# A change to a kernel

A Trainium2 kernel in raw Bass. Each change is traced through the code before it is run; then its result is given, and at the end why.

## The kernel

This version passes the check below. Parts that the changes do not touch are left out, as marked.

~~~python
# ... lines 1 to 4 stand in the diff
F32 = mybir.dt.float32
BF16 = mybir.dt.bfloat16
I32 = mybir.dt.int32
ALU = mybir.AluOpType
ACT = mybir.ActivationFunctionType
AX_X = mybir.AxisListType.X
P = 128
B, T, D = 32, 256, 128
PAIRS = B // 2
TOK = 2 * T
TILES = TOK // P
EPS = 1e-5
H, G, HD = 16, 4, 8
QB = 8
NB = T // QB
KROWS = G * HD
# ... lines 21 to 25 left out
GROUPS = 4
# ... lines 27 to 29 left out
ALL_GROUPS = GROUPS * PAIRS
# ... lines 31 to 34 left out
NE, NG, TOPK, TOPG, ROUTE_SCALE = 16, 4, 4, 2, 2.5
# ... lines 36 to 41 left out
BATCHES = 32
HB = 6
XSLOTS = 3
# ... lines 45 to 52 stand in the diff
    ("wo_x", (P, G * D)), ("e_near", (SQ * HD, SUBS * T)), ("e_far", (SQ * HD, SUBS * T)), ("wg_t", (P, NE)), ("w1_t", (P, NE * P)),
    ("w3_t", (P, NE * P)), ("w2_t", (P, NE * P)), ("b1_r", (1, NE * P)), ("b3_c", (P, NE)), ("b2_r", (WROWS, D)),
    ("one_of", (BPARTS, BPARTS)), ("c_t", (P, 2 * B)), ("wmod", (P, 2 * 6 * D)), ("win_t", (P, 2 * DI)),
# ... lines 56 to 58 left out
    ("ident", (P, P)), ("mask_d", (P, G * QB)), ("sel_r", (P, P)), ("tie", (P, NG * NG)), ("sel_d", (P, 2 * 32)),
]
def build(nc, dram, out, q_rows, w_rows_d, dt_rows, bc_rows):
    ctx = ExitStack()
    with ctx:
        def sb(name, shape, dt=F32):
            return ctx.enter_context(nc.sbuf_tensor(name, shape, dt))
        def sem(name):
            return ctx.enter_context(nc.semaphore(name))
        bank = [ctx.enter_context(nc.psum_tensor(f"bank{k}", [P, 512], F32)) for k in range(8)]
# ... lines 69 to 92 left out
        tie = sb("tie", [P, NG * NG])
        mod = sb("mod", [P, 12, B])
        zero64 = sb("zero64", [P, NE])
# ... lines 96 to 135 left out
        work = sb("work", [P, HB * TOK + RING * 2 * TOK])
        def cut(lo, n):
            return work[:, lo:lo + n]
# ... lines 139 to 142 left out
        hb = [cut(k * TOK, TOK) for k in range(HB)]
        ring = [cut((HB + 2 * k) * TOK, 2 * TOK).rearrange("p (r t) -> p r t", r=2) for k in range(RING)]
        conv_s, conv_t = step[:, 0, :], step[:, 2, :]
# ... lines 146 to 163 stand in the diff
                        rstd=sb("rstd_" + name, [P, TILES]), nw=sb("nw_" + name, [P, TILES]), xn=xn,
                        s_st=sem(name + "_st"), s_mv=sem(name + "_mv"), s_nw=sem(name + "_nw"), s_rstd=sem(name + "_rstd"),
                        s_xn=sem(name + "_xn"), s_tr=sem(name + "_tr"), s_h=s_done)
# ... lines 167 to 201 left out
        a_s, a_max, a_exp, a_t, a_tc, a_pv, a_ao, a_inv, a_dg, a_r, a_on = (
            sem("a_" + n) for n in ("s", "max", "exp", "t", "tc", "pv", "ao", "inv", "dg", "r", "on"))
        a_wo, a_y, a_back, a_res = (sem("a_" + n) for n in ("wo", "y", "back", "res"))
        m_logit, m_exp, m_ch, m_wt, m_cp, m_out = (sem("m_" + n) for n in ("logit", "exp", "ch", "wt", "cp", "out"))
        m_in = [sem(f"m_in{k}") for k in range(WB)]
        m_g, m_t, m_a, m_u, m_b, m_p, m_w2 = (sem("m_" + n) for n in ("g", "t", "a", "u", "b", "p", "w2"))
# ... lines 208 to 214 left out
        s_in = [sem(f"s_in{k}") for k in range(RING)]
        s_da, s_dbx, s_h, s_hc, s_y, s_g, s_yv = (sem("s_" + n) for n in ("da", "dbx", "h", "hc", "y", "g", "yv"))
# ... lines 217 to 223 left out
        def tile(ap, t):
            return ap[:, t * P:(t + 1) * P]
        def tokens(ap):
# ... lines 227 to 261 stand in the diff
        LAST_AT = {
            1: dict(
                m_store_sync=187, s_rows_sync=345, s_rows_in_sync=[348, 352, 351, 354],
                s_store_sync=[340, 345], f_store_sync=527, a_back_tensor=150, m_weights_tensor=186,
                m_back_tensor=276, s_turned_tensor=293, s_in_x_tensor=[298, 317],
                s_step_tensor=[330, 331], s_rows_tensor=335, s_in_z_tensor=[398, 412],
                f_out_tensor=494, f_back_tensor=507, f_turned_tensor=519, f_mix_tensor=523,
                f_end_tensor=528, b_norm_scalar=157, b_turned_scalar=159, m_weights_scalar=188,
# ... lines 270 to 277 stand in the diff
                f_root_gpsimd=500,
            ),
            2: dict(
                s_rows_sync=354, s_rows_in_sync=[361, 365, 365, 368], s_store_sync=[347, 354],
                a_back_tensor=150, b_turned_tensor=159, m_weights_tensor=177, m_back_tensor=309,
                s_turned_tensor=311, s_in_x_tensor=[328, 334], s_step_tensor=[344, 345],
                s_rows_tensor=349, s_in_z_tensor=[393, 395], f_out_tensor=504, f_back_tensor=505,
                f_turned_tensor=519, f_mix_tensor=520, f_end_tensor=528, b_turned_scalar=159,
                m_weights_scalar=179, m_end_scalar=299, s_norm_scalar=313, s_turned_scalar=319,
                s_conv_scalar=[331, 339], s_step_scalar=[346, 347], s_rows_scalar=353,
                s_z_scalar=[393, 396], f_out_scalar=508, f_turned_scalar=521, f_norm_scalar=519,
                f_mix_scalar=525, a_end_vector=151, m_end_vector=305, s_stats_vector=306,
                s_conv_vector=[[329, 329, 330, 330], [335, 336, 338, 340]], s_silu_vector=[332,
                340], s_step_vector=[345, 355], s_zgate_vector=[390, 398], s_end_vector=[442, 498],
                f_res_vector=508, f_stats_vector=508, f_end_vector=526, s_root_gpsimd=307,
# ... lines 293 to 301 stand in the diff
            ),
        }
# ... lines 304 to 307 left out
        FREE_LAG = dict(
            m_gate_tensor=1, m_up_tensor=2, m_down_tensor=8, m_tanh_scalar=2, m_up_vector=3,
            m_silu_vector=2, m_weigh_gpsimd=4, m_fetch_sync=-3,
# ... lines 311 to 338 left out
        def ups_before(st):
            lag = EXPERT + AT["m_up_tensor"]
            return max(0, min(FREE, (st - 1 - lag) // EVERY + 1))
# ... lines 342 to 354 left out
        def gap(at):
            return -((EXPERT + AT["m_gate_tensor"] - 1 - at) // EVERY)
        GAP = dict(back=gap(AT["m_back_tensor"]), turned=gap(AT["s_turned_tensor"]), x=[gap(at) for at in AT["s_in_x_tensor"]],
                   step=gap(AT["s_step_tensor"][1]), rows=gap(AT["s_rows_tensor"]), out=gap(AT["f_out_tensor"]),
                   z=[gap(at) for at in AT["s_in_z_tensor"]])
# ... lines 360 to 363 left out
        def batch_due(name, st):
            p, rest = divmod(st - SCAN - AT[name], STEPS)
            if rest in BATCH_AT and 0 <= p < PAIRS - len(LAST_AT):
                return p, BATCH_AT.index(rest)
            return next(((p, at.index(st - LATE_LAG[name])) for p, at in LATE_AT.items() if st - LATE_LAG[name] in at), None)
        def groups_valued(st):
            return max(0, min(ALL_GROUPS, (st - 1 - AT["a_values_tensor"]) // GROUP_STEPS + 1))
        def ln_stats_vector(dve, L, x, p):
            if p:
                dve.wait_ge(L["s_xn"], p)
            for t in range(TILES):
                last = nc.vector.bn_stats(L["st"][:, t, :], x[:, t, :])
            last.then_inc(L["s_st"], 1)
            dve.wait_ge(L["s_st"], p + 1)
            for t in range(TILES):
# ... lines 379 to 406 stand in the diff
                last = nc.scalar.activation(L["xn"][:, t, :], x[:, t, :], ACT.Identity, bias=L["nw"][:, t:t + 1],
                                            scale=L["rstd"][:, t:t + 1])
            last.then_inc(L["s_xn"], 1)
        def ln_tensor(pe, L, dst, p):
            pe.wait_ge(L["s_xn"], p + 1)
            for t in range(TILES):
                last = nc.tensor.transpose(tile(dst, t), L["xn"][:, t, :], ident[:, :])
            last.then_inc(L["s_tr"], 1)
        def ln_out_scalar(act, L, p, shift, scale, src, h):
            act.wait_ge(L["s_tr"], p + 1)
# ... lines 417 to 419 left out
            last.then_inc(L["s_h"], 1)
# ... lines 421 to 428 left out
        def a_turned_tensor(pe, p, st):
            if groups_valued(st):
                pe.wait_ge(a_on, groups_valued(st))
# ... lines 432 to 473 left out
        def a_store_sync(sp, p):
# ... lines 475 to 480 left out
        def a_scatter_sync(sp, p, b, k, j):
# ... lines 482 to 486 left out
            for r in range(2):
                t0 = b * T + r * (T // 2) + SQ * Q_SUBS * k
                rows = q_rows[t0:t0 + SQ * Q_SUBS, :]
                lo = 64 * r + KROWS + HD * j
                sp.dma_start(q_all[lo:lo + HD, subs, H * j:H * (j + 1)],
                             rows.rearrange("(x a) (d h) -> a d x h", a=SQ, h=H)[j]).then_inc(qa_in[Q_PIECES * b + k], 16)
                own = q_all[64 * r + HD * j:64 * r + HD * (j + 1), subs, :].rearrange("p x (a h) -> p (x a) h", h=H)
                heads = slice(j * (H // G), (j + 1) * (H // G))
                sp.dma_start(own[:, :, heads],
                             rows.rearrange("t (d h) -> d t h", h=H)[:, :, heads]).then_inc(qg_in[Q_PIECES * b + k], 16)
        def a_spread_sync(sp, p, b, q):
# ... lines 498 to 501 left out
            for r in range(2):
                sp.dma_start(ke_k[r][:, q * KE_SUBS:(q + 1) * KE_SUBS, :],
                             half(k_t[p % 2], b).unsqueeze(1).broadcast_to([KROWS, KE_SUBS, T])).then_inc(ke_in[q], 16)
# ... lines 505 to 519 stand in the diff
                        x = x0 + 2 * k + h
                        last = nc.tensor.matmul(bank[r][64 * h:64 * h + 64, k * T:(k + 1) * T], q_all[64 * r:64 * r + QROWS, x, :],
                                                ke_q[r][:, x, :], start=True, stop=True)
                    if k:
                        last.then_inc(a_s, 1)
        def a_max_vector(dve, n):
            c = n % CHUNKS
            dve.wait_ge(a_s, n + 1)
            nc.vector.tensor_reduce(nmax[:, 2 * c:2 * c + 2], bank[n % 2][:, :].rearrange("p (k t) -> p k t", k=2),
                                    AX_X, ALU.max, negate=True).then_inc(a_max, 1)
        def a_exp_scalar(act, n):
            c = n % CHUNKS
            act.wait_ge(a_max, n + 1)
            if n >= 2:
                act.wait_ge(a_t, n - 1)
            for k in range(2):
                i = 2 * c + k
                last = nc.scalar.activation(probs[:, n % 2, k, :], bank[n % 2][:, k * T:(k + 1) * T], ACT.Exp,
# ... lines 538 to 554 stand in the diff
            p, g = divmod(n, GROUPS)
            pe.wait_ge(a_tc, CPG * (n + 1))
            if n:
                pe.wait_ge(a_on, n)
# ... lines 559 to 567 left out
            if g == 3:
                ended = before("f_back_tensor", GROUP_STEPS * n + AT["a_values_tensor"])
# ... lines 570 to 577 left out
        def a_values_scalar(act, n):
            act.wait_ge(a_pv, n + 1)
            if n:
                act.wait_ge(a_on, n)
            nc.scalar.activation(ao_raw[:, :], bank[3][:, :], ACT.Copy).then_inc(a_ao, 1)
        def a_inverse_vector(dve, n):
            cols = slice(BPG * (n % GROUPS), BPG * (n % GROUPS + 1))
            dve.wait_ge(a_exp, CPG * (n + 1))
            nc.vector.reciprocal(rinv[:, cols], rsum[:, cols]).then_inc(a_inv, 1)
            dve.wait_ge(a_inv, n + 1)
            if n:
                dve.wait_ge(a_r, n)
# ... lines 590 to 597 stand in the diff
            dve.wait_ge(a_r, n + 1)
            if n >= 2 and n % 2 == 0:
                dve.wait_ge(a_wo, n // 2)
            cols = slice(BPG * QB * (n % 2), BPG * QB * (n % 2 + 1))
            by_query = "p (t g) -> p t g"
            nc.vector.tensor_tensor(ao[:, :, cols].rearrange("p g t -> p t g"), ao_raw[:, :].rearrange(by_query, g=G),
                                    bank[3][:, :].rearrange(by_query, g=G), ALU.mult).then_inc(a_on, 1)
        def a_out_tensor(pe, p, b):
            pe.wait_ge(a_on, GROUPS * p + 2 * (b + 1))
# ... lines 607 to 617 left out
        def a_back_tensor(pe, p):
# ... lines 619 to 623 left out
        def a_end_vector(dve, p):
# ... lines 625 to 628 left out
            nc.vector.tensor_tensor(x1[:, p % 2, :, :], x_in[:, :, :], tokens(bank[3]), ALU.add).then_inc(a_res, 1)
        def b_stats_vector(dve, p):
            dve.wait_ge(a_res, p + 1)
            ln_stats_vector(dve, LN_B, x1[:, p % 2, :, :], p)
        def b_turned_tensor(pe, p):
            pe.wait_ge(a_res, p + 1)
            ln_tensor(pe, LN_B, bank[3], p)
        def b_norm_scalar(act, p):
            act.wait_ge(a_back, p + 1)
            ln_norm_scalar(act, LN_B, x1[:, p % 2, :, :], p)
        def b_turned_scalar(act, p):
# ... lines 640 to 642 left out
        def m_logits_tensor(pe, p):
# ... lines 644 to 647 left out
        def m_logits_scalar(act, p):
            act.wait_ge(m_logit, p + 1)
            if p:
                act.wait_ge(m_ch, ROUTE_STEPS * p)
            nc.scalar.activation(gate[:, :, :].rearrange("p t e -> p (t e)"), bank[3][:, 0:TILES * NE], ACT.Exp,
                                 scale=-1.0).then_inc(m_exp, 1)
        def m_route_vector(dve, p, k):
            if k == 0:
                dve.wait_ge(m_exp, p + 1)
                if p:
                    dve.wait_ge(m_wt, p)
# ... lines 659 to 688 stand in the diff
            elif k == 9:
                nc.vector.scalar_tensor_tensor(masked[:, :, :].rearrange(flat_e, g=NG), open_, -1.0,
                                               masked[:, :, :].rearrange(flat_e, g=NG), ALU.add, ALU.add).then_inc(m_ch, 1)
            elif k == 10:
                for t in range(TILES):
                    last = nc.vector.max(top8[:, t, :], masked[:, t, :])
# ... lines 695 to 722 stand in the diff
                pe.wait_ge(a_on, groups_valued(st))
            for t in range(TILES):
                last = nc.tensor.transpose(tile(bank[3], t)[0:WROWS, :], we[:, t, :], ident[:, :])
            last.then_inc(m_wt, 1)
        def m_weights_scalar(act, p):
# ... lines 728 to 732 left out
        def m_store_sync(sp, p):
# ... lines 734 to 738 left out
        def m_fetch_sync(sp, p, e):
# ... lines 740 to 744 left out
            sp.dma_start(w_bc[:, n % WB, :], w_rows_d[e:e + 1, :].broadcast_to([P, TOK])).then_inc(m_in[n % WB], 16)
# ... lines 746 to 756 left out
        def m_gate_tensor(pe, p, e):
# ... lines 758 to 760 left out
            if n >= FREE:
                pe.wait_ge(a_exp, ALL_CHUNKS)
                pe.wait_ge(m_b, FREE)
                pe.wait_ge(m_a, n)
            else:
                m_gate_waits_tensor(pe, n)
# ... lines 767 to 772 stand in the diff
                pe.wait_ge(n_h, (n - GAP["turned"]) // NE + 1)
            for h in range(NH):
# ... lines 775 to 780 left out
            if n >= GAP["out"] and (n - GAP["out"]) % NE == 0:
                pe.wait_ge(f_y, (n - GAP["out"]) // NE + 1)
# ... lines 783 to 790 stand in the diff
            if n:
                act.wait_ge(m_a, n)
            nc.scalar.activation(th[:, :], gate_bank(n)[:, :], ACT.Tanh, scale=0.5).then_inc(m_t, 1)
        def m_silu_vector(dve, p, e):
# ... lines 795 to 798 left out
            nc.vector.scalar_tensor_tensor(zh[:, n % 3, :], th[:, :], 1.0, gate_bank(n)[:, :], ALU.add, ALU.mult).then_inc(m_a, 1)
        def m_up_tensor(pe, p, e, st):
            n = NE * p + e
            if n < FREE:
                pe.wait_ge(a_exp, min(st // 8, ALL_CHUNKS // 2 - 1) * 2 + 1)
            else:
                pe.wait_ge(a_exp, ALL_CHUNKS)
            if n:
                pe.wait_ge(m_b, n)
            nc.tensor.matmul(up_bank(n)[:, :], w3_t[:, e, :], h_b[:, p % 2, :], start=True, stop=True).then_inc(m_u, 1)
        def m_up_vector(dve, p, e):
            n = NE * p + e
            dve.wait_ge(m_u, n + 1)
            dve.wait_ge(m_a, n + 1)
            nc.vector.scalar_tensor_tensor(zh[:, n % 3, :], up_bank(n)[:, :], b3_c[:, e:e + 1], zh[:, n % 3, :],
                                           ALU.add, ALU.mult).then_inc(m_b, 1)
        def m_weigh_gpsimd(pool, p, e):
            n = NE * p + e
            pool.wait_ge(m_b, n + 1)
            pool.wait_ge(m_in[n % WB], 16 * (n // WB + 1))
            nc.gpsimd.tensor_tensor(zh[:, n % 3, :], zh[:, n % 3, :], w_bc[:, n % WB, :], ALU.mult).then_inc(m_p, 1)
# ... lines 820 to 823 left out
        def m_end_scalar(act, p):
# ... lines 825 to 829 left out
        def m_back_tensor(pe, p):
            pe.wait_ge(b_y, p + 1)
            pe.wait_ge(m_a, experts_by(GAP["back"], p))
# ... lines 833 to 835 left out
        def m_end_vector(dve, p):
# ... lines 837 to 839 left out
            nc.vector.tensor_tensor(x_b[:, p % 2, :, :], x1[:, p % 2, :, :], tokens(bank[4]), ALU.add).then_inc(b_x, 1)
        def s_stats_vector(dve, p):
            dve.wait_ge(b_x, p + 1)
            ln_stats_vector(dve, LN_S, x_b[:, p % 2, :, :], p)
        def s_norm_scalar(act, p):
# ... lines 845 to 848 left out
        def s_turned_tensor(pe, p):
            pe.wait_ge(b_x, p + 1)
            pe.wait_ge(m_a, experts_by(GAP["turned"], p))
# ... lines 852 to 856 left out
        def s_in_x_tensor(pe, p, h):
            pe.wait_ge(n_h, p + 1)
            pe.wait_ge(m_a, experts_by(GAP["x"][h], p))
# ... lines 860 to 862 left out
        def s_in_z_tensor(pe, p, h):
            pe.wait_ge(m_a, experts_by(GAP["z"][h], p))
# ... lines 865 to 871 left out
        def s_conv_vector(dve, p, h, back):
            a, x = (ap.rearrange("p (b t) -> p b t", b=2) for ap in (conv_s, bank[4][:, :]))
            if back == 0:
# ... lines 875 to 879 left out
                nc.vector.tensor_scalar(a, x, conv_w[:, h, KC - 1:KC], conv_b[:, h:h + 1], ALU.mult, ALU.add).then_inc(s_cv, 1)
            else:
                dve.wait_ge(s_cv, KC * (2 * p + h) + back)
                nc.vector.scalar_tensor_tensor(a[:, :, back:], x[:, :, 0:T - back], conv_w[:, h, KC - 1 - back:KC - back],
                                               a[:, :, back:], ALU.mult, ALU.add).then_inc(s_cv, 1)
# ... lines 885 to 891 left out
        def s_silu_vector(dve, p, h):
# ... lines 893 to 898 left out
            nc.vector.scalar_tensor_tensor(x_conv(p, h), conv_t, 1.0, conv_s, ALU.add, ALU.mult).then_inc(s_xc, 1)
# ... lines 900 to 913 left out
        def s_step_vector(dve, p, h):
# ... lines 915 to 919 left out
            nc.vector.tensor_tensor(dt_x[h], dt_s[h], x_conv(p, h), ALU.mult).then_inc(s_dtx_p, 1)
        def s_rows_tensor(pe, p):
            pe.wait_ge(s_dt, NH * (p + 1))
            pe.wait_ge(m_a, experts_by(GAP["rows"], p))
# ... lines 924 to 935 left out
        def s_zgate_vector(dve, p, h):
# ... lines 937 to 939 left out
            nc.vector.scalar_tensor_tensor(z_gate[:, h, :], gz_t[h], 1.0, bank[4][:, :], ALU.add, ALU.mult).then_inc(s_zg, 1)
# ... lines 941 to 944 left out
        def s_zero_last_vector(dve):
            dve.wait_ge(m_b, NE * PAIRS)
            nc.vector.memset(segments(bank[1][:, :])[:, :, 0:1], 0.0).then_inc(s_z1, 1)
        def s_rows_sync(sp, p):
# ... lines 949 to 953 left out
        def s_store_sync(sp, p, h):
            sp.wait_ge(s_dtx_p, 2 * p + h + 1)
            if p:
                for k in range(RING):
                    sp.wait_ge(s_in[k], 16 * FETCHES // RING * (p - 1) + 16 * FETCHES // RING // 2 * (h + 1))
# ... lines 959 to 964 left out
        def s_rows_in_sync(sp, p, k):
# ... lines 966 to 973 left out
            sp.dma_start(bc[:, k, :], bc_rows[8 * k:8 * k + 8, :].unsqueeze(0).broadcast_to([DC, P // DC, TOK])).then_inc(bc_in[k], 16)
# ... lines 975 to 988 left out
        def s_fetch_sync(sp, p, n):
# ... lines 990 to 996 left out
            sp.dma_start(ring[n % RING].rearrange("p r t -> p (r t)"),
                         dt_rows[DC * j:DC * (j + 1), :].unsqueeze(1).broadcast_to([DC, P // DC, 2 * TOK])).then_inc(s_in[n % RING], 16)
        def landed(p, n):
            return 16 * (FETCHES // RING * p + n // RING + 1)
# ... lines 1001 to 1003 left out
        def s_rows_copy_scalar(act, p, s):
# ... lines 1005 to 1007 left out
            elif s == 0:
                act.wait_ge(a_tc, ALL_CHUNKS)
            else:
                act.wait_ge(m_a, NE * PAIRS)
            nc.scalar.activation(c_bank[s][:, :], bc[:, SG + s, :], ACT.Copy).then_inc(s_c, 1)
        def s_decay_scalar(act, p, m):
            n, j, s = batch(m)
# ... lines 1015 to 1036 stand in the diff
            dve.wait_ge(s_dbx, at + 1)
            dve.wait_ge(s_da, at + 1)
            nc.vector.tensor_tensor_scan(hb[at % HB], decay_bank(p, m)[:, :], hb[at % HB], 0.0, ALU.mult, ALU.add).then_inc(s_h, 1)
        def s_read_gpsimd(pool, p, m):
            at = BATCHES * p + m
            pool.wait_ge(s_h, at + 1)
            if m in (0, 4):
                pool.wait_ge(bc_in[SG + batch(m)[2]], 16 * (p + 1))
            nc.gpsimd.tensor_tensor(hb[at % HB], hb[at % HB], bc[:, SG + batch(m)[2], :], ALU.mult).then_inc(s_hc, 1)
        def s_read_vector(dve, p, m):
            s = batch(m)[2]
            at = BATCHES * p + m
            dve.wait_ge(s_h, at + 1)
            if m in (0, 4, 8):
                dve.wait_ge(s_c, copies(p, m))
            nc.vector.tensor_tensor(hb[at % HB], hb[at % HB], c_bank[s][:, :], ALU.mult).then_inc(s_hd, 1)
        def s_sum_tensor(pe, p, m):
# ... lines 1054 to 1066 left out
            last.then_inc(s_y, 1)
        def s_end_vector(dve, p, h):
            dve.wait_ge(s_zg, 2 * p + h + 1)
            dve.wait_ge(s_y, BATCHES // 4 * p + BATCHES // 8 * (h + 1))
            nc.vector.scalar_tensor_tensor(z_gate[:, h, :], z_gate[:, h, :], 0.5, bank[7][:, :], ALU.mult, ALU.mult).then_inc(s_g, 1)
            dve.wait_ge(s_g, 2 * p + h + 1)
            nc.vector.scalar_tensor_tensor(z_gate[:, h, :], x_conv(p, h), d_par[:, h:h + 1], z_gate[:, h, :],
                                           ALU.mult, ALU.add).then_inc(s_yv, 1)
        def f_out_tensor(pe, p):
            pe.wait_ge(s_yv, NH * (p + 1))
            pe.wait_ge(m_a, experts_by(GAP["out"], p))
# ... lines 1078 to 1090 left out
        def f_back_tensor(pe, p, st):
            pe.wait_ge(f_y, p + 1)
            if groups_valued(st):
                pe.wait_ge(a_on, groups_valued(st))
            back_tensor(y_x, bank[3], f_bk)
        def f_res_vector(dve, p):
            dve.wait_ge(f_bk, 2 * p + 1)
            nc.vector.tensor_tensor(x_b[:, p % 2, :, :], x_b[:, p % 2, :, :], tokens(bank[3]), ALU.add).then_inc(f_x3, 1)
        def f_stats_vector(dve, p):
# ... lines 1100 to 1104 left out
        def f_turned_tensor(pe, p):
            pe.wait_ge(f_x3, p + 1)
            pe.wait_ge(a_on, groups_valued(place("f_turned_tensor", p)))
# ... lines 1108 to 1127 left out
        def f_end_vector(dve, p):
            dve.wait_ge(f_bk, 2 * p + 2)
            nc.vector.tensor_tensor(x_b[:, p % 2, :, :], x_b[:, p % 2, :, :], tokens(bank[3]), ALU.add).then_inc(f_x, 1)
        def f_store_sync(sp, p):
            sp.wait_ge(f_x, p + 1)
            sp.dma_start(out[p].rearrange("(t q) d -> q t d", q=P), x_b[:, p % 2, :, :]).then_inc(o_out[p % 2], 16)
        def step_sync(sp, st):
# ... lines 1135 to 1142 left out
            if p is not None:
                if p:
                    sp.wait_ge(a_res, p)
                sp.wait_ge(a_xn, before("x_a_sync", st))
# ... lines 1147 to 1227 left out
            p = due("a_back_tensor", st)
            if p is not None:
                a_back_tensor(pe, p)
            p = due("b_turned_tensor", st)
            if p is not None:
                b_turned_tensor(pe, p)
            p = due("m_logits_tensor", st)
            if p is not None:
                m_logits_tensor(pe, p)
            p = due("m_weights_tensor", st)
            if p is not None:
                m_weights_tensor(pe, p, st)
            p = due("m_back_tensor", st)
# ... lines 1241 to 1359 left out
        def step_vector(dve, st):
# ... lines 1361 to 1379 left out
            n = group_due(AT["a_scale_vector"], st)
            if n is not None:
                a_scale_vector(dve, n)
            p = due("a_stats_vector", st)
# ... lines 1384 to 1386 left out
            p = due("a_end_vector", st)
            if p is not None:
                a_end_vector(dve, p)
            p = due("b_stats_vector", st)
            if p is not None:
                b_stats_vector(dve, p)
            for k in range(ROUTE_STEPS):
                p = due("m_route_vector", st, k)
                if p is not None:
                    m_route_vector(dve, p, k)
            p = due("m_end_vector", st)
            if p is not None:
                m_end_vector(dve, p)
            p = due("s_stats_vector", st)
            if p is not None:
                s_stats_vector(dve, p)
# ... lines 1403 to 1454 left out
        def b1_parts_vector(dve, k):
# ... lines 1456 to 1471 left out
            elif k < 8:
                dve.wait_ge(b1_step, 5)
                part = (b1_p, b1_m, b1_l)[k - 5]
                nc.vector.tensor_scalar(part, part, one_of[:, k - 5:k - 4], None, ALU.mult).then_inc(b1_step, 1)
            elif k == 8:
                dve.wait_ge(b1_step, 8)
                nc.vector.tensor_tensor(b1_p, b1_p, b1_m, ALU.add).then_inc(b1_step, 1)
            else:
                dve.wait_ge(b1_step, 9)
                nc.vector.tensor_tensor(b1_p, b1_p, b1_l, ALU.add).then_inc(b1_done, 1)
# ... lines 1482 to 1499 left out
        def setup_vector(dve):
# ... lines 1501 to 1503 left out
            nc.vector.tensor_scalar(b2_r, b2_r, 2.0, None, ALU.mult).then_inc(b2_done, 1)
            dve.wait_ge(s_nega, 1)
            nc.vector.tensor_scalar(neg_a[:, :], neg_a[:, :], -1.0, None, ALU.mult).then_inc(s_setv, 1)
# ... lines 1507 to 1617 left out
def kernel(**inputs):
# ... lines 1619 to 1643 left out
    tie = np.tile((j[None, :] < j[:, None]).astype(one).reshape(1, -1), (P, 1))
# ... lines 1645 to 1662 left out
    for name, shape in IN_SHAPES:
# ... lines 1664 to 1674 left out
~~~

## The check

Each version is built for the chip and then run in the instruction-level simulator with its race detector on. The run must end, and the outputs must be finite and agree with the reference within bounds. A version can fail by a data race, a semaphore race, a deadlock, NaN or inf, wrong values, a read of memory that it has not written, or a refusal by the build. The simulator fills memory that was never written with NaN and refuses most reads of bytes that still belong to an earlier tile.

## Change 1, to the kernel above

~~~diff
--- before.py
+++ after.py
@@ -1,4 +1,5 @@
 import itertools
+import math
 from contextlib import ExitStack
 import concourse.bass as bass
 from concourse import mybir
@@ -45,8 +46,7 @@
 RING = 4
 FETCHES = DI // DC
 ROOT_SEED = 0x5F3759DF
-ROOT_STEPS = 3
-ROOT_MARKS = 3 + 4 * ROOT_STEPS
+ROOT_MARKS = 10
 SA, CA, GA, SB, CB, GB = range(6)
 IN_SHAPES = [
     ("x", (PAIRS, TOK, D)), ("wq_t", (P, P)), ("wk_t", (P, KROWS)), ("wv_t", (P, KROWS)),
@@ -146,18 +146,25 @@
         dt_s = [step[:, 0, :], step[:, 2, :]]
         dt_x = [step[:, 1, :], step[:, 0, :]]
         gz_t = [step[:, 2, :], step[:, 1, :]]
+        def route(lo, *shape):
+            ap = bank[3][:, lo:lo + math.prod(shape)]
+            if len(shape) == 1:
+                return ap
+            if len(shape) == 2:
+                return ap.rearrange("p (a b) -> p a b", b=shape[1])
+            return ap.rearrange("p (a b c) -> p a b c", b=shape[1], c=shape[2])
         gate = sb("gate", [P, TILES, NE])
         score = sb("score", [P, TILES, NE])
         masked = sb("masked", [P, TILES, NE])
         picked = sb("picked", [P, TILES, NE])
-        equal = sb("equal", [P, TILES, NE])
         prefix = sb("prefix", [P, TILES, NE])
-        top8 = sb("top8", [P, TILES, 8])
-        few = sb("few", [P, TILES])
         gmax = sb("gmax", [P, TILES, NG])
         beats = sb("beats", [P, TILES, NG, NG])
-        ties = sb("ties", [P, TILES, NG, NG])
-        grank = sb("grank", [P, TILES, NG])
+        gate_p, ties_p, equal_p, picked_p = (route(64 * k, TILES, NE) for k in range(4))
+        ties = route(64, TILES, NG, NG)
+        gmax_p, open_p = (route(256 + 16 * k, TILES, NG) for k in range(2))
+        top8 = route(288, TILES, 8)
+        few = route(320, TILES)
         we = sb("we", [P, TILES, WROWS])
         def ln_buffers(name, xn, s_done):
             return dict(st=sb("st_" + name, [P, TILES, 6]), mv=sb("mv_" + name, [P, TILES, 2]), sd=sb("sd_" + name, [P, TILES]),
@@ -227,35 +234,34 @@
             return ap.rearrange("p (t d) -> p t d", t=TILES)
         STEPS = 4 * CHUNKS
         LAST_PAIR, FREE_PAIR = PAIRS - 1, PAIRS - 2
-        ROUTE_STEPS, EXPERT, EVERY = 21, 192, 8
+        ROUTE_STEPS, EXPERT, EVERY = 20, 192, 8
         SCAN = 388
         GROUP_STEPS = 4 * CPG
         FIRST, LAST = -101, STEPS * (PAIRS - 1) + 535
         AT = dict(
             a_out_tensor=[77, 144], a_out_scalar=[77, 146], s_end_vector=[449, 503],
             a_spread_sync=[[-24, -26, -7, 5], [19, 35, 48, 69]], a_scatter_sync=[[-18, 10], [40,
-            68]], x_a_sync=-108, x_res_sync=104, a_store_sync=-33, m_store_sync=179,
-            m_fetch_sync=-8, s_rows_sync=376, s_rows_in_sync=[378, 391, 386, 380],
+            68]], x_a_sync=-108, x_res_sync=104, a_store_sync=-33, m_store_sync=183,
+            m_fetch_sync=-9, s_rows_sync=376, s_rows_in_sync=[378, 391, 386, 380],
             s_store_sync=[372, 374], s_fetch_sync=-12, f_store_sync=539, m_gate_tensor=1,
             m_up_tensor=5, m_down_tensor=11, a_turn_tensor=[6, 9], a_values_tensor=39,
             a_inverse_tensor=41, s_sum_tensor=6, a_turned_tensor=-47, a_keys_tensor=-40,
             a_values_in_tensor=-35, a_query_tensor=-32, f_end_tensor=530, a_back_tensor=148,
-            b_turned_tensor=157, m_logits_tensor=165, m_weights_tensor=178, m_back_tensor=326,
+            b_turned_tensor=157, m_logits_tensor=165, m_weights_tensor=181, m_back_tensor=326,
             s_turned_tensor=341, s_in_x_tensor=[347, 357], s_step_tensor=[367, 367],
             s_rows_tensor=372, s_in_z_tensor=[391, 396], f_out_tensor=507, f_back_tensor=510,
             f_turned_tensor=524, f_mix_tensor=527, s_decay_scalar=-1, m_tanh_scalar=3,
             a_turn_scalar=[9, 12], a_exp_scalar=[3, 5], a_values_scalar=42, a_norm_scalar=-51,
             a_turned_scalar=-42, a_keys_scalar=-39, a_values_in_scalar=-34, a_query_scalar=-29,
-            b_norm_scalar=158, b_turned_scalar=161, m_logits_scalar=167, m_weights_scalar=179,
+            b_norm_scalar=158, b_turned_scalar=161, m_logits_scalar=167, m_weights_scalar=182,
             m_end_scalar=324, s_norm_scalar=337, s_turned_scalar=344, s_conv_scalar=[351, 361],
             s_step_scalar=[367, 370], s_rows_scalar=373, s_z_scalar=[392, 399], f_out_scalar=510,
             f_turned_scalar=525, f_norm_scalar=524, f_mix_scalar=527, s_scan_vector=1,
             a_max_vector=[2, 3], m_up_vector=6, m_silu_vector=3, a_inverse_vector=34,
-            a_scale_vector=45, a_stats_vector=-89, a_end_vector=149, b_stats_vector=152,
-            m_route_vector=[167, 167, 167, 167, 169, 169, 169, 169, 170, 170, 170, 171, 172, 172,
-            173, 173, 174, 174, 174, 178, 178], m_end_vector=327, s_stats_vector=328,
+            a_scale_vector=45, a_stats_vector=-82, a_end_vector=149, b_stats_vector=152,
+            m_route_vector=[174, 174, 174, 175, 175, 175, 175, 176, 176, 176, 177, 177, 177, 177, 178, 178, 178, 178, 179, 179], m_end_vector=327, s_stats_vector=328,
             s_conv_vector=[[348, 352, 352, 352], [359, 360, 360, 360]], s_silu_vector=[357, 364],
-            s_zgate_vector=[392, 399], f_res_vector=512, f_stats_vector=519, f_end_vector=532,
+            s_zgate_vector=[392, 399], f_res_vector=512, f_stats_vector=512, f_end_vector=532,
             s_read_gpsimd=4, m_weigh_gpsimd=8, s_input_gpsimd=-3, a_root_gpsimd=-81,
             b_root_gpsimd=154, s_root_gpsimd=328, f_root_gpsimd=521, s_step_vector=[368, 372],
         )
@@ -270,8 +276,7 @@
                 m_end_scalar=282, s_norm_scalar=294, s_turned_scalar=294, s_conv_scalar=[315, 329],
                 s_step_scalar=[334, 334], s_rows_scalar=342, s_z_scalar=[401, 417],
                 f_out_scalar=498, f_turned_scalar=528, f_norm_scalar=523, f_mix_scalar=528,
-                a_end_vector=152, m_route_vector=[166, 168, 169, 170, 170, 170, 175, 175, 177, 177,
-                178, 179, 179, 180, 181, 182, 184, 184, 185, 186, 186], m_end_vector=281,
+                a_end_vector=152, m_route_vector=[166, 168, 169, 170, 170, 170, 175, 175, 177, 177, 178, 179, 179, 180, 181, 182, 184, 184, 185, 186], m_end_vector=281,
                 s_stats_vector=283, s_conv_vector=[[303, 308, 308, 310], [323, 324, 325, 325]],
                 s_silu_vector=[314, 325], s_step_vector=[333, 340], s_zgate_vector=[405, 419],
                 s_end_vector=[418, 480], f_res_vector=506, f_stats_vector=512, s_root_gpsimd=285,
@@ -293,9 +298,9 @@
                 f_root_gpsimd=515,
             ),
             3: dict(
-                f_store_sync=534, a_back_tensor=149, b_turned_tensor=157, m_weights_tensor=178,
+                f_store_sync=534, a_back_tensor=149, b_turned_tensor=157, m_weights_tensor=181,
                 s_rows_tensor=373, f_out_tensor=504, f_turned_tensor=523, f_end_tensor=530,
-                b_turned_scalar=165, m_weights_scalar=180, m_end_scalar=323, s_norm_scalar=331,
+                b_turned_scalar=165, m_weights_scalar=182, m_end_scalar=323, s_norm_scalar=331,
                 f_out_scalar=511, f_turned_scalar=523, f_norm_scalar=521, a_end_vector=151,
                 s_silu_vector=[352, 360], s_step_vector=[364, 367], s_end_vector=[449, 500],
                 f_stats_vector=514,
@@ -379,28 +384,31 @@
                 last = nc.vector.bn_aggr(L["mv"][:, t, :], L["st"][:, t, :])
             last.then_inc(L["s_mv"], 1)
         def ln_root_gpsimd(pool, L, p):
+            pool.wait_ge(L["s_mv"], p + 1)
+            if p:
+                pool.wait_ge(L["s_xn"], p)
             v, y, t, n = L["sd"][:, :], L["rstd"][:, :], L["nw"][:, :], ROOT_MARKS * p
-            pool.wait_ge(L["s_mv"], p + 1)
-            if p:
-                pool.wait_ge(L["s_xn"], p)
             nc.gpsimd.tensor_scalar(v, L["mv"][:, :, 1], EPS, None, ALU.add).then_inc(L["s_nw"], 1)
             pool.wait_ge(L["s_nw"], n + 1)
             nc.gpsimd.tensor_scalar(y.bitcast(I32), v.bitcast(I32), -0.5, float(ROOT_SEED), ALU.mult, ALU.add).then_inc(L["s_nw"], 1)
-            n += 2
-            for k in range(ROOT_STEPS):
-                pool.wait_ge(L["s_nw"], n)
-                nc.gpsimd.tensor_tensor(t, v, y, ALU.mult).then_inc(L["s_nw"], 1)
-                pool.wait_ge(L["s_nw"], n + 1)
-                nc.gpsimd.tensor_tensor(t, t, y, ALU.mult).then_inc(L["s_nw"], 1)
-                pool.wait_ge(L["s_nw"], n + 2)
-                nc.gpsimd.tensor_scalar(t, t, -0.5, 1.5, ALU.mult, ALU.add).then_inc(L["s_nw"], 1)
-                pool.wait_ge(L["s_nw"], n + 3)
-                nc.gpsimd.tensor_tensor(y, y, t, ALU.mult).then_inc(L["s_nw"], 1)
-                n += 4
-            pool.wait_ge(L["s_nw"], n)
-            nc.gpsimd.tensor_tensor(t, y, L["mv"][:, :, 0], ALU.mult).then_inc(L["s_nw"], 1)
-            pool.wait_ge(L["s_nw"], n + 1)
-            nc.gpsimd.tensor_scalar(t, t, -1.0, None, ALU.mult).then_inc(L["s_rstd"], 1)
+            pool.wait_ge(L["s_nw"], n + 2)
+            nc.gpsimd.tensor_tensor(t, v, y, ALU.mult).then_inc(L["s_nw"], 1)
+            pool.wait_ge(L["s_nw"], n + 3)
+            nc.gpsimd.scalar_tensor_tensor(t, t, -0.5, y, ALU.mult, ALU.mult).then_inc(L["s_nw"], 1)
+            pool.wait_ge(L["s_nw"], n + 4)
+            nc.gpsimd.scalar_tensor_tensor(y, t, 1.5, y, ALU.add, ALU.mult).then_inc(L["s_nw"], 1)
+            pool.wait_ge(L["s_nw"], n + 5)
+            nc.gpsimd.tensor_tensor(t, v, y, ALU.mult).then_inc(L["s_nw"], 1)
+            pool.wait_ge(L["s_nw"], n + 6)
+            nc.gpsimd.scalar_tensor_tensor(t, t, -1.0, y, ALU.mult, ALU.mult).then_inc(L["s_nw"], 1)
+            pool.wait_ge(L["s_nw"], n + 7)
+            nc.gpsimd.tensor_scalar(v, t, 0.375, 1.25, ALU.mult, ALU.add).then_inc(L["s_nw"], 1)
+            pool.wait_ge(L["s_nw"], n + 8)
+            nc.gpsimd.tensor_tensor(t, v, t, ALU.mult).then_inc(L["s_nw"], 1)
+            pool.wait_ge(L["s_nw"], n + 9)
+            nc.gpsimd.scalar_tensor_tensor(y, t, 1.875, y, ALU.add, ALU.mult).then_inc(L["s_nw"], 1)
+            pool.wait_ge(L["s_nw"], n + 10)
+            nc.gpsimd.scalar_tensor_tensor(t, L["mv"][:, :, 0], -1.0, y, ALU.mult, ALU.mult).then_inc(L["s_rstd"], 1)
         def ln_norm_scalar(act, L, x, p):
             act.wait_ge(L["s_rstd"], p + 1)
             for t in range(TILES):
@@ -505,15 +513,15 @@
         def a_scores_tensor(pe, n, st):
             p, c = divmod(n, CHUNKS)
             b, x0 = c // (CHUNKS // 2), 2 * (c % (CHUNKS // 2))
+            if ups_before(st):
+                pe.wait_ge(m_b, ups_before(st))
+            if n:
+                pe.wait_ge(a_exp, n)
             if x0 % Q_SUBS == 0:
                 pe.wait_ge(qa_in[Q_PIECES * b + x0 // Q_SUBS], 16 * QB * (p + 1))
                 pe.wait_ge(qg_in[Q_PIECES * b + x0 // Q_SUBS], 16 * QB * (p + 1))
             if x0 % KE_SUBS == 0:
                 pe.wait_ge(ke_in[x0 // KE_SUBS], 32 * (2 * p + b + 1))
-            if n:
-                pe.wait_ge(a_exp, n)
-            if ups_before(st):
-                pe.wait_ge(m_b, ups_before(st))
             for k in range(2):
                 for r in range(2):
                     for h in range(2):
@@ -538,17 +546,17 @@
                                             bias=nmax[:, i:i + 1], accum_out=rsum[:, i:i + 1])
             last.then_inc(a_exp, 1)
         def a_turn_tensor(pe, n):
-            pe.wait_ge(a_exp, n + 1)
             if n:
                 pe.wait_ge(a_tc, n)
+            pe.wait_ge(a_exp, n + 1)
             for kh in range(2):
                 for k in range(2):
                     last = nc.tensor.transpose(tile(bank[2], 2 * kh + k), probs[:, n % 2, k, kh * P:(kh + 1) * P], ident[:, :])
             last.then_inc(a_t, 1)
         def a_turn_scalar(act, n):
-            act.wait_ge(a_t, n + 1)
             if n % CPG == 0 and n:
                 act.wait_ge(a_pv, n // CPG)
+            act.wait_ge(a_t, n + 1)
             by_head = probs_t[:, n % CPG, :, :, :].rearrange("p k i (r c) -> p (k i) r c", r=H // G)
             nc.scalar.activation(by_head, bank[2][:, :].rearrange("p (x c r) -> p x r c", x=4, r=H // G), ACT.Copy).then_inc(a_tc, 1)
         def a_values_tensor(pe, n):
@@ -590,8 +598,8 @@
             nc.vector.tensor_tensor(dg[:, :, :], rinv[:, cols].unsqueeze(2).broadcast_to([P, BPG, G * QB]),
                                     mask_d[:, :].unsqueeze(1).broadcast_to([P, BPG, G * QB]), ALU.mult).then_inc(a_dg, 1)
         def a_inverse_tensor(pe, n):
+            pe.wait_ge(a_ao, n + 1)
             pe.wait_ge(a_dg, n + 1)
-            pe.wait_ge(a_ao, n + 1)
             nc.tensor.matmul(bank[3][:, :], sel_r[:, :], dg[:, :, :].rearrange("p i c -> p (i c)"), start=True,
                              stop=True).then_inc(a_r, 1)
         def a_scale_vector(dve, n):
@@ -659,30 +667,32 @@
             if ROUTE_STEPS * p + k:
                 dve.wait_ge(m_ch, ROUTE_STEPS * p + k)
             by_group = [P, TILES, NG, NG]
-            other, own = gmax[:, :, :].unsqueeze(2).broadcast_to(by_group), gmax[:, :, :].unsqueeze(3).broadcast_to(by_group)
+            other, own = gmax[:, :, :].unsqueeze(2).broadcast_to(by_group), gmax_p.unsqueeze(3).broadcast_to(by_group)
             flat_g, flat_e = "p t j i -> p t (j i)", "p t (g k) -> p (t g) k"
-            open_ = grank[:, :, :].rearrange("p t g -> p (t g)").unsqueeze(2).broadcast_to([P, TILES * NG, NE // NG])
+            open_ = open_p.rearrange("p t g -> p (t g)").unsqueeze(2).broadcast_to([P, TILES * NG, NE // NG])
             fourth = top8[:, :, TOPK - 1:TOPK].broadcast_to([P, TILES, NE])
-            few_e = few[:, :].unsqueeze(2).broadcast_to([P, TILES, NE])
+            few_e = few.unsqueeze(2).broadcast_to([P, TILES, NE])
             if k == 0:
-                nc.vector.tensor_scalar(gate[:, :, :], gate[:, :, :], 1.0, None, ALU.add).then_inc(m_ch, 1)
+                nc.vector.tensor_scalar(gate_p, gate[:, :, :], 1.0, None, ALU.add).then_inc(m_ch, 1)
             elif k == 1:
-                nc.vector.reciprocal(score[:, :, :], gate[:, :, :]).then_inc(m_ch, 1)
+                nc.vector.reciprocal(score[:, :, :], gate_p).then_inc(m_ch, 1)
             elif k == 2:
-                nc.vector.tensor_reduce(gmax[:, :, :], score[:, :, :].rearrange("p t (g k) -> p t g k", g=NG), AX_X,
-                                        ALU.max).then_inc(m_ch, 1)
+                by_member = score[:, :, :].rearrange("p t (g k) -> p t g k", g=NG)
+                nc.vector.tensor_reduce(gmax[:, :, :], by_member, AX_X, ALU.max)
+                nc.vector.tensor_reduce(gmax_p, by_member, AX_X, ALU.max).then_inc(m_ch, 1)
             elif k == 3:
                 nc.vector.tensor_tensor(beats[:, :, :, :], other, own, ALU.is_gt)
-                nc.vector.tensor_tensor(ties[:, :, :, :], other, own, ALU.is_equal).then_inc(m_ch, 1)
+                nc.vector.tensor_tensor(ties, other, own, ALU.is_equal).then_inc(m_ch, 1)
             elif k == 4:
-                nc.vector.tensor_tensor(ties[:, :, :, :].rearrange(flat_g), ties[:, :, :, :].rearrange(flat_g),
-                                        tie[:, :].unsqueeze(1).broadcast_to([P, TILES, NG * NG]), ALU.mult).then_inc(m_ch, 1)
+                nc.vector.tensor_tensor(ties_p, ties_p, tie[:, :].unsqueeze(1).broadcast_to([P, TILES, NG * NG]),
+                                        ALU.mult).then_inc(m_ch, 1)
             elif k == 5:
-                nc.vector.tensor_tensor(beats[:, :, :, :], beats[:, :, :, :], ties[:, :, :, :], ALU.add).then_inc(m_ch, 1)
+                nc.vector.tensor_tensor(beats[:, :, :, :].rearrange(flat_g), beats[:, :, :, :].rearrange(flat_g), ties_p,
+                                        ALU.add).then_inc(m_ch, 1)
             elif k == 6:
-                nc.vector.tensor_reduce(grank[:, :, :], beats[:, :, :, :], AX_X, ALU.add).then_inc(m_ch, 1)
+                nc.vector.tensor_reduce(open_p, beats[:, :, :, :], AX_X, ALU.add).then_inc(m_ch, 1)
             elif k == 7:
-                nc.vector.tensor_scalar(grank[:, :, :], grank[:, :, :], TOPG - 0.5, None, ALU.is_lt).then_inc(m_ch, 1)
+                nc.vector.tensor_scalar(open_p, open_p, TOPG - 0.5, None, ALU.is_lt).then_inc(m_ch, 1)
             elif k == 8:
                 nc.vector.tensor_tensor(masked[:, :, :].rearrange(flat_e, g=NG), score[:, :, :].rearrange(flat_e, g=NG), open_,
                                         ALU.mult).then_inc(m_ch, 1)
@@ -695,28 +705,27 @@
                 last.then_inc(m_ch, 1)
             elif k == 11:
                 nc.vector.tensor_tensor(picked[:, :, :], masked[:, :, :], fourth, ALU.is_gt)
-                nc.vector.tensor_tensor(equal[:, :, :], masked[:, :, :], fourth, ALU.is_equal).then_inc(m_ch, 1)
+                nc.vector.tensor_tensor(equal_p, masked[:, :, :], fourth, ALU.is_equal).then_inc(m_ch, 1)
             elif k == 12:
                 for t in range(TILES):
-                    nc.vector.tensor_tensor_scan(prefix[:, t, :], equal[:, t, :], zero64[:, :], 0.0, ALU.add, ALU.add)
-                nc.vector.tensor_reduce(few[:, :], picked[:, :, :], AX_X, ALU.add).then_inc(m_ch, 1)
+                    nc.vector.tensor_tensor_scan(prefix[:, t, :], equal_p[:, t, :], zero64[:, :], 0.0, ALU.add, ALU.add)
+                nc.vector.tensor_reduce(few, picked[:, :, :], AX_X, ALU.add).then_inc(m_ch, 1)
             elif k == 13:
                 nc.vector.tensor_tensor(prefix[:, :, :], prefix[:, :, :], few_e, ALU.add).then_inc(m_ch, 1)
             elif k == 14:
-                nc.vector.scalar_tensor_tensor(equal[:, :, :], prefix[:, :, :], TOPK + 0.5, equal[:, :, :], ALU.is_lt,
+                nc.vector.scalar_tensor_tensor(equal_p, prefix[:, :, :], TOPK + 0.5, equal_p, ALU.is_lt,
                                                ALU.mult).then_inc(m_ch, 1)
             elif k == 15:
-                nc.vector.tensor_tensor(picked[:, :, :], picked[:, :, :], equal[:, :, :], ALU.add).then_inc(m_ch, 1)
+                nc.vector.tensor_tensor(picked_p, picked[:, :, :], equal_p, ALU.add).then_inc(m_ch, 1)
             elif k == 16:
-                nc.vector.tensor_tensor(picked[:, :, :], picked[:, :, :], score[:, :, :], ALU.mult).then_inc(m_ch, 1)
+                nc.vector.tensor_tensor(picked[:, :, :], picked_p, score[:, :, :], ALU.mult).then_inc(m_ch, 1)
             elif k == 17:
-                nc.vector.tensor_reduce(few[:, :], picked[:, :, :], AX_X, ALU.add).then_inc(m_ch, 1)
+                nc.vector.tensor_reduce(few, picked[:, :, :], AX_X, ALU.add).then_inc(m_ch, 1)
             elif k == 18:
-                nc.vector.reciprocal(few[:, :], few[:, :]).then_inc(m_ch, 1)
-            elif k == 19:
-                nc.vector.tensor_scalar(few[:, :], few[:, :], 0.5 * ROUTE_SCALE, None, ALU.mult).then_inc(m_ch, 1)
+                nc.vector.reciprocal(few, few).then_inc(m_ch, 1)
             else:
-                nc.vector.tensor_tensor(we[:, :, 0:NE], picked[:, :, :], few_e, ALU.mult).then_inc(m_ch, 1)
+                nc.vector.scalar_tensor_tensor(we[:, :, 0:NE], picked[:, :, :], 0.5 * ROUTE_SCALE, few_e, ALU.mult,
+                                               ALU.mult).then_inc(m_ch, 1)
         def m_weights_tensor(pe, p, st):
             pe.wait_ge(m_ch, ROUTE_STEPS * (p + 1))
             if groups_valued(st):
@@ -767,6 +776,8 @@
             nc.tensor.matmul(gate_bank(n)[:, :], b1_w[:, e * P:(e + 1) * P], ones[:, :], start=True, stop=False)
             nc.tensor.matmul(gate_bank(n)[:, :], w1_t[:, e, :], h_b[:, p % 2, :], start=False, stop=True).then_inc(m_g, 1)
         def m_gate_waits_tensor(pe, n):
+            if n:
+                pe.wait_ge(m_a, n)
             if n >= GAP["back"] and (n - GAP["back"]) % NE == 0:
                 pe.wait_ge(b_x, (n - GAP["back"]) // NE + 1)
             if n >= GAP["turned"] and (n - GAP["turned"]) % NE == 0:
@@ -783,8 +794,6 @@
             for h in range(NH):
                 if n >= GAP["z"][h] and (n - GAP["z"][h]) % NE == 0:
                     pe.wait_ge(s_zg, 2 * ((n - GAP["z"][h]) // NE) + h + 1)
-            if n:
-                pe.wait_ge(m_a, n)
         def m_tanh_scalar(act, p, e):
             n = NE * p + e
             act.wait_ge(m_g, n + 1)
@@ -1015,22 +1024,22 @@
             at = BATCHES * p + m
             if at == 0:
                 act.wait_ge(s_z0, 1)
-            act.wait_ge(s_in[n % RING], landed(p, n))
             if p >= FREE_PAIR and (p, m) != (FREE_PAIR, 0):
+                act.wait_ge(s_h, at - 1)
                 act.wait_ge(s_z1, 1)
-                act.wait_ge(s_h, at - 1)
             elif at:
                 act.wait_ge(s_h, at)
+            act.wait_ge(s_in[n % RING], landed(p, n))
             nc.scalar.activation(segments(decay_bank(p, m)[:, :])[:, :, 1:], segments(ring[n % RING][:, 0, :])[:, :, 1:], ACT.Exp,
                                  scale=neg_a[:, SG * j + s:SG * j + s + 1]).then_inc(s_da, 1)
         def s_input_gpsimd(pool, p, m):
             n, j, s = batch(m)
             at = BATCHES * p + m
+            if at >= HB:
+                pool.wait_ge(s_y, (at - HB) // 4 + 1)
+            pool.wait_ge(s_in[n % RING], landed(p, n))
             if m in (0, 4):
                 pool.wait_ge(bc_in[s], 16 * (p + 1))
-            pool.wait_ge(s_in[n % RING], landed(p, n))
-            if at >= HB:
-                pool.wait_ge(s_y, (at - HB) // 4 + 1)
             nc.gpsimd.tensor_tensor(hb[at % HB], ring[n % RING][:, 1, :], bc[:, s, :], ALU.mult).then_inc(s_dbx, 1)
         def s_scan_vector(dve, p, m):
             at = BATCHES * p + m
~~~

### Trace

1. Hunks in order.
   - `import math`; `ROOT_STEPS` goes and `ROOT_MARKS = 10`.
   - `route(...)` cuts views from `bank[3]`; SBUF `equal`, `top8`, `few`, `ties` and `grank` go.
   - `ROUTE_STEPS` goes from 21 to 20; `AT` moves the route, weights, `m_store_sync`, `m_fetch_sync`, `a_stats_vector` and `f_stats_vector`.
   - `LAST_AT[1]` loses one route entry; `LAST_AT[3]` moves the weights.
   - `ln_root_gpsimd` is rewritten over `sd`, `rstd`, `nw` and `s_nw`.
   - Waits swap places in `a_scores_tensor`, the turns, `a_inverse_tensor`, `m_gate_waits_tensor`, `s_decay_scalar` and `s_input_gpsimd`.
   - `m_route_vector` uses the bank 3 views and merges its last two operations.

2. View layout. With TILES=4, NE=16, NG=4:
   - `gate_p` 0:64, `ties_p` and `ties` 64:128, `equal_p` 128:192, `picked_p` 192:256.
   - `gmax_p` 256:272, `open_p` 272:288, `top8` 288:320, `few` 320:324.

   Only the two names for ties share columns, by intent. All fit in 512 fp32 columns, and every partition start is 0.

3. Are the Vector operands legal? The Trainium skill's PSUM page lets a Vector instruction take one PSUM tensor input; a second reads as zeros. PSUM inputs by k, for the operations that take two tensors:
   - k=3 `own` (`other` is SBUF `gmax`); k=4 `ties_p`; k=5 `ties_p` with SBUF `beats`.
   - k=8 and k=9 `open_`; k=11 `fourth`; k=12 `equal_p` with SBUF `zero64`.
   - k=13 `few_e`; k=14 `equal_p` with SBUF `prefix`; k=15 `equal_p`; k=16 `picked_p` with SBUF `score`; k=19 `few_e` with SBUF `picked`.

   None has two. The double reduction at k=2 exists to give k=3 one copy in each memory. All writes are fp32, so the narrow-write warning does not apply.

4. Is each view written before it is read? `gate_p` k=0 then 1; `gmax` and `gmax_p` k=2 then 3; `ties` k=3 then 4 and 5; `open_p` k=6, then 7 to 9; `top8` k=10 then 11; `equal_p` k=11 then 12, 14, 15; `few` k=12 then 13, rewritten k=17 and 18, read 19; `picked_p` k=15 then 16. Each k waits `m_ch` at `ROUTE_STEPS * p + k`. Where a step has two instructions, only the last increments, but the Vector queue is in order and the flush between operations keeps the earlier one's finish ahead. The values match the old chain, since multiplying by 0.5*2.5 is merely folded into k=19.

5. Counts. The default list holds 3+4+3+4+4+2 = 20 entries, `LAST_AT[1]` also holds 20. The increments per pair are 20, and the printed waits use `ROUTE_STEPS`.

6. Who else uses bank 3 during the route? The printed lags imply CHUNKS=32, STEPS=128, CPG=8, GROUP_STEPS=32 (2 chunks per 8 steps in `m_up_tensor`; 16 experts times EVERY=8). Relative to pair p, groups touch bank 3 at 167 (`a_values_tensor`), 169 (`a_inverse_tensor`), 170 (`a_values_scalar`) and 173 (`a_scale_vector`), then again from 199. The route now runs at 174 to 179. In `step_vector`, `a_scale_vector` is called before the route, and it waits `dve.wait_ge(a_r, n + 1)`; therefore PE's last write is complete before k=0 writes. ACT's read of `bank[3]` for `ao_raw` precedes the inverse matmul through `pe.wait_ge(a_ao, n + 1)`. The logits read precedes k=0 through `m_exp`. DVE's own read in `a_scale_vector` is followed in order by k=0's write.

7. Next PE write into bank 3: `m_weights_tensor` waits `m_ch` at `ROUTE_STEPS * (p + 1)`, so all twenty steps are done. The route occupies 46 to 51 and the weights 53. Nothing lands inside.

8. Last pair, list 166 to 186: no group follows n=63, whose scale is at 141, and pair 12's `f_end_tensor` falls near 146 on its scale. Logits at 165 come after these in PE order, and `m_exp` covers them. The weights at 186 wait for `m_ch`.

9. `LAST_AT[2]` keeps `m_weights_tensor=177` and `m_weights_scalar=179`, while its route uses the default ending at 179. Can this cycle? PE stops at 177 until Vector finishes step 179. Vector's `a_max` at 178 and 179 needs scores from the start of that eight-step period, before 177. `m_silu` at 179 needs the tanh at 179, which needs the gate matmul at 177. A cycle needs `m_silu` ahead of the route in Vector's step, with either the gate behind the weights on PE or the tanh behind the weights on ACT. Those call places are left out. The printed runs show that neither the expert calls on Vector nor those on PE sit among the once-per-pair calls, so they are grouped before or after. If grouped alike on all engines, both cases escape: placed first, gate and tanh precede; placed last, the route precedes `m_silu`. The step does not show a deadlock, but the order is not fully printed.

10. Sync: `m_store_sync=183` and `m_fetch_sync=-9` give expert 0's fetch at 192-9 = 183, the same step as its pair's store. If the fetch were called first and waited for that store, the queue would stop. The order and the waits are left out, so this stays an open risk. For the last pair, 187 against 188 is clear.

11. Reciprocal root. Increments: add 1, seed 2, then 3 to 10, and the final goes to `s_rstd`; waits n+1 to n+10 match `ROOT_MARKS`. First round: t = -0.5·v·y², y·(1.5+t), which is Newton. Second: t = -w with w = v·y², v = 1.25-0.375w, t = -1.25w+0.375w², y·(1.875+t), the cubic-order step. A seed error near 3% becomes about 0.2%, then about 1e-8. `v` is overwritten only after its last read, at n+7. Final `nw` = -mean·y, as before. Reuse for pair p waits `s_xn`. For `scalar_tensor_tensor` on this engine the Trainium skill does not say; all operands are SBUF fp32, so PSUM's ban on GpSimd is not met.

12. The swapped waits stay in front of the same instruction, so the conjunction is unchanged. The moved `m_a` wait in `m_gate_waits_tensor` still precedes the gate matmul. `a_stats` at -82 precedes its root at -81, and `f_stats` at 512 shares a step with `f_res`, whose calls are not printed.

13. Weighing: no certain fault is found. The riskiest new access is k=0's write of `gate_p` into bank 3 right after a group; it is closed by `dve.wait_ge(a_r, n + 1)` in the preceding `a_scale_vector`, and on the far side by the `m_ch` wait in `m_weights_tensor`. The remaining danger is a deadlock from the same-step orders of steps 9 and 10. The forecast is a pass.

Verdict before the run: it passes the check (chance of passing: 76 in 100).

### Result

The version was refused by the build.

~~~text
ValueError: I-77: Engine Pool is invalid for TensorScalarPtr instruction. Must be DVE. A scalar_tensor_tensor runs only on the Vector engine (DVE), and the compiler refuses the program. Use nc.vector.scalar_tensor_tensor
  line 1681, in kernel: build(nc, dram, out, q_rows, w_rows_d, dt_rows, bc_rows)
  line 1526, in build: @block.gpsimd
  line 1532, in _: ln_root_gpsimd(pool, LN_A, 0)
  line 397, in ln_root_gpsimd: nc.gpsimd.scalar_tensor_tensor(t, t, -0.5, y, ALU.mult, ALU.mult).then_inc(L["s_nw"], 1)
~~~

## Trying a fix

The message says that `scalar_tensor_tensor` runs only on the Vector engine. It stops in `ln_root_gpsimd`, called for LN_A at pair 0, at `nc.gpsimd.scalar_tensor_tensor(t, t, -0.5, y, ALU.mult, ALU.mult)`. The change's rewrite of the root brought that form in. The build stops at the first such call, but four more follow: the update with 1.5, the product with -1.0, the update with 1.875 and the final `nw`. Each must become `tensor_scalar` and `tensor_tensor`, which Pool already uses here. Keeping them on Pool leaves the handoffs `s_mv`, `s_xn` and `s_rstd` alone, where Vector would need new ones. The Newton round and the cubic-order round stay. Marks are 2 before the rounds, 4 and 6 within them, and 1 before the final negation: `ROOT_MARKS` is 13.

~~~diff
--- before.py
+++ after.py
@@ -47,5 +47,5 @@
 FETCHES = DI // DC
 ROOT_SEED = 0x5F3759DF
-ROOT_MARKS = 10
+ROOT_MARKS = 13
 SA, CA, GA, SB, CB, GB = range(6)
 IN_SHAPES = [
@@ -395,19 +395,25 @@
             nc.gpsimd.tensor_tensor(t, v, y, ALU.mult).then_inc(L["s_nw"], 1)
             pool.wait_ge(L["s_nw"], n + 3)
-            nc.gpsimd.scalar_tensor_tensor(t, t, -0.5, y, ALU.mult, ALU.mult).then_inc(L["s_nw"], 1)
+            nc.gpsimd.tensor_tensor(t, t, y, ALU.mult).then_inc(L["s_nw"], 1)
             pool.wait_ge(L["s_nw"], n + 4)
-            nc.gpsimd.scalar_tensor_tensor(y, t, 1.5, y, ALU.add, ALU.mult).then_inc(L["s_nw"], 1)
+            nc.gpsimd.tensor_scalar(t, t, -0.5, 1.5, ALU.mult, ALU.add).then_inc(L["s_nw"], 1)
             pool.wait_ge(L["s_nw"], n + 5)
+            nc.gpsimd.tensor_tensor(y, y, t, ALU.mult).then_inc(L["s_nw"], 1)
+            pool.wait_ge(L["s_nw"], n + 6)
             nc.gpsimd.tensor_tensor(t, v, y, ALU.mult).then_inc(L["s_nw"], 1)
-            pool.wait_ge(L["s_nw"], n + 6)
-            nc.gpsimd.scalar_tensor_tensor(t, t, -1.0, y, ALU.mult, ALU.mult).then_inc(L["s_nw"], 1)
             pool.wait_ge(L["s_nw"], n + 7)
-            nc.gpsimd.tensor_scalar(v, t, 0.375, 1.25, ALU.mult, ALU.add).then_inc(L["s_nw"], 1)
+            nc.gpsimd.tensor_tensor(t, t, y, ALU.mult).then_inc(L["s_nw"], 1)
             pool.wait_ge(L["s_nw"], n + 8)
+            nc.gpsimd.tensor_scalar(v, t, 0.375, -1.25, ALU.mult, ALU.add).then_inc(L["s_nw"], 1)
+            pool.wait_ge(L["s_nw"], n + 9)
             nc.gpsimd.tensor_tensor(t, v, t, ALU.mult).then_inc(L["s_nw"], 1)
-            pool.wait_ge(L["s_nw"], n + 9)
-            nc.gpsimd.scalar_tensor_tensor(y, t, 1.875, y, ALU.add, ALU.mult).then_inc(L["s_nw"], 1)
             pool.wait_ge(L["s_nw"], n + 10)
-            nc.gpsimd.scalar_tensor_tensor(t, L["mv"][:, :, 0], -1.0, y, ALU.mult, ALU.mult).then_inc(L["s_rstd"], 1)
+            nc.gpsimd.tensor_scalar(t, t, 1.875, None, ALU.add).then_inc(L["s_nw"], 1)
+            pool.wait_ge(L["s_nw"], n + 11)
+            nc.gpsimd.tensor_tensor(y, y, t, ALU.mult).then_inc(L["s_nw"], 1)
+            pool.wait_ge(L["s_nw"], n + 12)
+            nc.gpsimd.tensor_tensor(t, y, L["mv"][:, :, 0], ALU.mult).then_inc(L["s_nw"], 1)
+            pool.wait_ge(L["s_nw"], n + 13)
+            nc.gpsimd.tensor_scalar(t, t, -1.0, None, ALU.mult).then_inc(L["s_rstd"], 1)
         def ln_norm_scalar(act, L, x, p):
             act.wait_ge(L["s_rstd"], p + 1)
~~~

All five refused calls are gone, and Pool keeps only forms the passing kernel used. Thirteen increments meet waits up to n + 13, each before the next use of `v`, `y` or `t`. With w = v·y², the second factor is 1.875 - 1.25w + 0.375w², as intended. The refusal hid the rest of the change: pair orders around `m_weights_tensor=177` and the fetch beside the store at 183 could still deadlock, and the bank 3 views are untried. Chance of passing: 77 in 100.

The patched version failed with a data race.

~~~text
RaceCondition: Single-core race (core 0)
WRITE(bank3) without proper synchronization with prior op READ(bank3) which is DVE instruction #2709, but this WRITE is only synchronized with DVE instructions through #2707.
Prior Instruction I-34648 : DVE TensorTensor wait:S[a_wo]>=30 out=[dt.float32@ao_set:[[1024, 128], [1, 128], [256, 4]]] in=[dt.float32@ao_raw_set:[[512, 128], [1, 512]], dt.float32@bank3_set:[[512, 128], [1, 512]]] op=AluOpType.mult  update:S[a_on]++1
Current Instruction I-34655 : DVE TensorScalarPtr wait:S[m_ch]>=280 out=[dt.float32@bank3_set:[[512, 128], [1, 64]]] in=[dt.float32@gate_set:[[64, 128], [1, 64]], 1] op0=AluOpType.add reverse0=False op1=AluOpType.bypass reverse1=False apply_transpose=False is_tensor_scalar_addr=False is_scalar_tensor_tensor=False is_tensor_tensor_scan=False negate_second_output=False  update:S[m_ch]++1
~~~

### A second try, on top of the first

The run shows the first fault gone: the build went through, and a second fault that it hid now shows. Both instructions are Vector's. The prior one is `a_scale_vector`: `a_wo` at 30 gives n=60, called at 32*60+45 = 1965. The current one is route k=0: `m_ch` at 280 = 20*14 gives p=14, called at 14*128+174 = 1966. The change redirected k=0 into `gate_p`, columns 0:64 of bank 3, which the scale reads. Queue order does not cover this pair, contrary to step 6; `a_r` covers only PE's write. Synchronization reaches #2707, the read is #2709. Vector must wait for that scale's own `a_on`, already issued: group 4p+4 precedes the route, so the count is 4p+5, capped at 64. Later steps wait `m_ch`.

~~~diff
--- before.py
+++ after.py
@@ -669,4 +669,5 @@
             if k == 0:
                 dve.wait_ge(m_exp, p + 1)
+                dve.wait_ge(a_on, min(ALL_GROUPS, GROUPS * (p + 1) + 1))
                 if p:
                     dve.wait_ge(m_wt, p)
~~~

For p=14 the wait asks for 61, exactly what the reported scale raises. Every default route starts at 174, after its scale at 173; the last pair starts at 166, after group 63 at 141, and asks for 64. The awaited increment always stands earlier in Vector's own queue, so no cycle arises. What remains is an order problem around the weights at 177 in pair 14, or a later hidden race. Chance of passing: 82 in 100.

The patched version passed the check.

The run ended clean, with no race and none of the deadlocks that steps 9 and 10 left open; the patched version was not run on a chip. It cures both faults. It gives up the five fused operations: thirteen marks replace ten, against fifteen before the change, and the two-round formula stays. The `a_on` wait stands at every pair's k=0, though only pair 14's lack was reported. No other printed place needs mending.

## Why change 1 failed

The first rule is the message's: Pool has no `scalar_tensor_tensor`. Before the change the root used only `tensor_tensor` and `tensor_scalar` there.

The second rule comes from the race detector: a Vector write over bytes that an earlier Vector instruction read needs a counted completion or an explicit drain between them, and the place in the queue is not enough. Before the change k=0 wrote the SBUF tensor `gate`, so no route write met the scale's read of bank 3.

On a chip. The build refuses this version, so no program exists and nothing reaches a chip.

The trace in hindsight. Step 11 went wrong at `nc.gpsimd.scalar_tensor_tensor`: it left open whether the engine takes it and went on with "all operands are SBUF fp32, so PSUM's ban on GpSimd is not met". That settles operand memory, not whether the engine has the instruction. The ten increments, the waits n+1 to n+10 and the polynomial decide nothing.

The printed code gave a warning: before the change every printed `scalar_tensor_tensor` is on `nc.vector`. Step 13 then dropped the open point and ranked bank 3 and the orders of steps 9 and 10 as the dangers. The patched version ran to its end with those orders as they were.

Bank 3 was a danger, but step 13 took `dve.wait_ge(a_r, n + 1)` to close it. That wait orders PE's write before the scale and says nothing about when the scale has finished its read. Step 6 filled that gap with "followed in order by k=0's write", and the detector refused this. Step 4 leaned on the flush between Vector operations too, and the flush is a gap between starts and not a fence for data; but there each k waits for a counted `m_ch` from the last instruction of the step before, which step 6's pair did not have. Steps in which only the last instruction increments stood in the passing kernel too, at k=3, 10, 11 and 12. The change adds one at k=2, and the last run reported none of them.

To carry over. When a change puts an instruction form on an engine where the kernel has not used it, check that the engine has that form before its operands and counts: here `scalar_tensor_tensor` is for the Vector engine only, and Pool is refused. When it moves a buffer onto shared bytes, find a counted wait, direct or through a chain of waits, for every earlier read and write of them by another engine, and a counted wait or an explicit drain for Vector's own before Vector writes there.
